# A change to a kernel

A Trainium2 kernel in raw Bass. Each change is traced through the code before it is run; then its result is given, and at the end why.

## The inputs

From the reference program:

~~~python
kernel_name = 'mk_xattn_ffn_d2_seqx_r4_86fa63'
~~~

The reference program's inputs, by name, type and shape:

~~~text
x: float32 [2, 1024, 256]
ctx_1024: float32 [2, 77, 256]
mask_Bx1x1xS2_ik0: int32 [2, 1, 1, 77]
L0_xattn_Wq: float32 [256, 256]
L0_xattn_bq: float32 [256]
L0_xattn_Wk: float32 [256, 256]
L0_xattn_bk: float32 [256]
L0_xattn_Wv: float32 [256, 256]
L0_xattn_bv: float32 [256]
L0_xattn_Wo: float32 [256, 256]
L0_xattn_bo: float32 [256]
L0_ffn_Wq: float32 [256, 1024]
L0_ffn_bq: float32 [1024]
L0_ffn_Wk: float32 [256, 1024]
L0_ffn_bk: float32 [1024]
L0_ffn_Wv: float32 [256, 1024]
L0_ffn_bv: float32 [1024]
L0_ffn_Wr: float32 [256, 16]
L0_ffn_br: float32 [16]
L0_ffn_Wo: float32 [256, 256]
L0_ffn_bo: float32 [256]
L1_ffn_w_router: float32 [256, 8]
L1_ffn_w1: float32 [8, 256, 1024]
L1_ffn_b1: float32 [8, 1024]
L1_ffn_w2: float32 [8, 1024, 256]
L1_ffn_b2: float32 [8, 256]
~~~

## The kernel

This version passes the check below. Parts that the changes do not touch are left out, as marked.

~~~python
from contextlib import ExitStack
import concourse.bass as bass
from concourse import mybir
ALU = mybir.AluOpType
ACT = mybir.ActivationFunctionType
AX = mybir.AxisListType
F32 = mybir.dt.float32
F32R = mybir.dt.float32r
BF16 = mybir.dt.bfloat16
I32 = mybir.dt.int32
U32 = mybir.dt.uint32
P = 128
B, S, D = 2, 1024, 256
KD = D // P
T = B * S // P
CH = 4
NC = T // CH
CW = CH * P
# ... lines 19 to 40 left out
class Link:
    def __init__(self, eng, sem):
        self.eng, self.sem, self.n, self.reg = eng, sem, 0, 0
    def __call__(self, ins, held=None):
# ... lines 45 to 47 left out
        if held is not None and not isinstance(self.reg, int):
# ... lines 49 to 58 left out
def cross_attention(nc, top, t, io):
    with ExitStack() as ctx:
        def sb(name, shape, dt=F32):
            return ctx.enter_context(nc.sbuf_tensor(name, shape, dt))
        def sem(name):
            return top.enter_context(nc.semaphore(name))
        NT = T // B
        W = B * P
# ... lines 67 to 69 left out
        x_all, ident = t["x_all"], t["ident"]
        xv = x_all[:].rearrange("p (b t) r -> p b t r", b=B)
        wk = sb("a_wk", [P, KD, KD, 2, P])
        wq, wv, wo = (sb(f"a_{n}", [P, KD, D]) for n in ("wq", "wv", "wo"))
# ... lines 74 to 98 left out
        psS = [ctx.enter_context(nc.psum_tensor(f"a_psS{m}", [P, 2, 512], F32)) for m in range(2)]
        psT = ctx.enter_context(nc.psum_tensor("a_psT", [P, 2, 512], F32))
        psX = ctx.enter_context(nc.psum_tensor("a_psX", [P, 2, W], F32))
        psQ = ctx.enter_context(nc.psum_tensor("a_psQ", [P, KD, W], F32))
# ... lines 103 to 114 left out
        (x_first, x_rest, w_in, c_in, v_in, warm, dve, pool_sem, var_ready, rstd_ready, xn_ready, bo_added, heads_ready,
         ident_ready, consts, keep_ready, k_ps, k_sb, kh_ready, kl_ready, v_ps, v_ready, vrep_ps,
# ... lines 117 to 124 left out
        def upto(eng, s, i, per, c):
            if not isinstance(i, int) or per * i + c > 0:
                eng.wait_ge(s, i * per + c)
        def reads(n):
            return min(n + 2, NT) + max(n - 2, 0) if isinstance(n, int) else n * 2
# ... lines 130 to 133 left out
        def _(sp):
# ... lines 135 to 164 left out
        def _(act):
# ... lines 166 to 169 left out
            act.dma_start(wq[:], io["xa_wq"]).then_inc(w_in, 16)
# ... lines 171 to 175 left out
            def copy_x(i, n):
                upto(act, xT_ps, i, 2, n + 1)
                act.copy(xnT[:], psX[:]).then_inc(x_read, 1)
            def query_high(i, n):
                upto(act, q_ps, i, 2, n + 1)
                upto(act, q_in, i, 2 * MOVES, MOVES * n)
                for m in range(KD):
                    ins = act.activation(qhi[:, m], psQ[:, m], ACT.Identity, bias=bq[:, m:m + 1], scale=1.0)
                ins.then_inc(q_hi, 1)
            def copy_h(i, n):
                upto(act, h_ps, i, 2, n + 1)
                act.copy(hT[:], psQ[:]).then_inc(h_sb, 1)
# ... lines 188 to 192 left out
            def normalise(i, n):
                upto(act, rstd_ready, i, 4, 2 * n + 2)
                upto(act, xT_ps, i, 2, n)
                for b in range(B):
                    xc = xv[:, b, 2 * i + n, 0:D] if isinstance(i, int) else \
# ... lines 198 to 220 left out
            def body(i):
                for g in range(2 * U):
                    c, u = divmod(g, U)
                    n = 2 * i + c if isinstance(i, int) else 2
                    if u == 0 and n >= 2:
                        copy_h(i, c - 2)
                    if not (isinstance(i, int) and 2 * U * i + g < LAG):
                        copy_p(i, g - LAG)
                    upto(act, sub_done, i, 2 * U, g + 1)
                    if u in BY_HEAD:
                        upto(act, pT_ps, i, 2 * U, g + 1 - U)
                        for head in range(HH):
                            a, j = divmod(head, GH)
                            ins = act.activation(pr[:, u, head * L:(head + 1) * L], psS[u % KD][:, a, j * L:(j + 1) * L],
# ... lines 235 to 254 left out
            token_tiles(0, 0, CH, lambda k: psS[0][:, k], 0)
            copy_p(end, -1)
            act.wait_ge(gx_ps, 2)
            token_tiles(1, 0, CH, lambda k: psS[1][:, k], 0)
            copy_h(end, -1)
            act.wait_ge(gx_ps, 3)
            for b in range(B):
                token_tiles(b, CH, NT - 1, lambda k: psS[k][:, b, 0:(NT - 1 - CH) * P], 1)
# ... lines 263 to 265 left out
        def _(pool):
# ... lines 267 to 288 left out
                half = slice((1 - a) * HP, (2 - a) * HP)
                link(pool.tensor_copy(fill[half], fills[half, a:a + 1]))
            pool.sem_inc(heads_ready, 1)
            link(pool.memset(ident[:], 0.0))
            pool.affine_select(out=ident[:], in_=ident[:], compare_op=ALU.not_equal, fill=1.0, base=0,
                               pattern=[[-1, P]], channel_multiplier=1).then_inc(ident_ready, 1)
            link(pool.memset(sel[:], 0.0))
            s3 = sel[:, 0:HL].rearrange("p (h l) -> p h l", h=HH)
            pool.affine_select(out=s3, in_=s3, compare_op=ALU.not_equal, fill=1.0, base=0,
                               pattern=[[0, HH], [-1, L]], channel_multiplier=1)
            link(pool.memset(vmask[:], 1.0))
            link(pool.affine_select(out=vmask[:], in_=vmask[:], compare_op=ALU.is_ge, fill=0.0, base=0,
                                    pattern=[[VR, VC], [-L, HH]], channel_multiplier=1))
            link(pool.affine_select(out=vmask[:], in_=vmask[:], compare_op=ALU.is_ge, fill=0.0, base=L - 1,
                                    pattern=[[-VR, VC], [L, HH]], channel_multiplier=-1))
            pool.memset(pr[:, :, HL:], 0.0).then_inc(consts, 1)
            power(0, 0)
            power(0, 1)
            pool.wait_ge(x_rest, 64)
            def body(i):
                for g in range(2 * U):
                    c, u = divmod(g, U)
# ... lines 311 to 316 stand in the diff
                                           ALU.add).then_inc(bo_added, 1)
                    if u == 1 and n + 2 < NT:
                        power(i, c + 2)
                    upto(pool, rs_ready, i, 2 * U, g + 1)
                    p3 = pr[:, u, 0:HL].rearrange("p (h l) -> p h l", h=HH)
                    pool.tensor_tensor(p3, p3, rs[:, u, :].unsqueeze(2).to_broadcast([P, HH, L]),
                                       ALU.mult).then_inc(pn_ready, 1)
                    if isinstance(i, int) and n == NT - 2:
                        (scale_queries, heads_constants, slot_constants, column_constants)[u]()
                    if isinstance(i, int) and n == NT - 1 and u == 1:
                        gate_power(0, 0, CH)
            def gate_power(at, first, last):
                pool.wait_ge(g_var, at + 1)
                r = grstd[:, :, first:last]
                pool.tensor_tensor(r, r, mhalf[:].unsqueeze(2).to_broadcast([P, B, last - first]),
                                   ALU.pow).then_inc(g_rstd, 1)
            def scale_queries():
                pool.wait_ge(gate_in, 16 * (2 + 2 * B))
                pool.tensor_scalar(bias_all[0:HD2, 0], bias_all[0:HD2, 0], HD2 ** -0.5, 0.0, ALU.mult, ALU.add)
                pool.wait_ge(fw_in, 16 * KD * NA)
                pool.tensor_scalar(fw[:, :, :, 0:HD2], fw[:, :, :, 0:HD2], HD2 ** -0.5, 0.0, ALU.mult, ALU.add)
            def heads_constants():
# ... lines 339 to 358 left out
            def column_constants():
# ... lines 360 to 362 left out
                pool.memset(t["g_warm"][:], 1.0)
# ... lines 364 to 377 left out
        def _(vec):
# ... lines 379 to 399 left out
            def query_low(i, n):
                upto(vec, q_hi, i, 2, n + 1)
                for m in range(KD):
                    ins = vec.scalar_tensor_tensor(qlo[:, m], psQ[:, m], bq[:, m:m + 1], qhi[:, m],
                                                   ALU.add, ALU.subtract)
                ins.then_inc(q_lo, 1)
            def add_output(i, n):
                upto(vec, o_ps, i, 2, n + 1)
                upto(vec, bo_added, i, 2, n + 1)
                xc = xv[:, :, 2 * i + n, 0:D] if isinstance(i, int) else \
                    xv[:, :, bass.ds(i * 2 + n, 1), 0:D].rearrange("p b a d -> p (b a) d")
                vec.tensor_tensor(xc, psX[:], xc, ALU.add).then_inc(x_read, 1)
# ... lines 412 to 421 left out
            variance(0, 0)
            link(vec.tensor_scalar(keep4[:], mask_i[:], 0, None, ALU.not_equal))
            link(vec.tensor_scalar(keep4[:], keep4[:], HD1 ** -0.5, None, ALU.mult))
            vec.tensor_scalar(drop[:], keep4[:], filled[:, 1:2], filled[:, 0:1], ALU.mult, ALU.add).then_inc(keep_ready, 1)
            normalise(0, 0)
            variance(0, 1)
            vec.wait_ge(k_ps, 1)
            for m in range(KD):
                for a in range(2):
                    ins = vec.scalar_tensor_tensor(kT[:, m, a], psS[m][:, a, 0:B * L].rearrange("p (b l) -> p b l", b=B),
                                                   bk[:, m, a:a + 1], keep4[:], ALU.add, ALU.mult)
            link(ins)
            vec.tensor_copy(khT[:], kT[:]).then_inc(k_sb, 1)
            vec.wait_ge(k_sb, 1)
            vec.wait_ge(warm, 2)
            for a in range(2):
                half = slice(a * HP, (a + 1) * HP)
                ins = vec.tensor_tensor(klT[half, :, a], kT[half, :, a], khT[half, :, a].bitcast(F32), ALU.subtract)
            link(ins)
            def masked_low(m):
                for a in range(2):
                    vec.tensor_tensor(kl[:, m, a], klT[:, m, a].unsqueeze(2).to_broadcast([P, B, GH, L]),
# ... lines 444 to 454 stand in the diff
            def value_block(i):
                b, m = divmod(i, KD)
                vec.wait_ge(vrep_ps, i + 1)
                vec.tensor_tensor(vblk[:, b, m].rearrange("p c (h d) -> p (c h) d", h=HH),
                                  wide(psT).rearrange("p (c d) -> p c d", d=HD1),
                                  vmask[:].rearrange("p c h -> p (c h)").unsqueeze(2)
                                  .to_broadcast([VR, VC * HH, HD1]), ALU.mult).then_inc(vblk_ready, 1)
            value_block(0)
            vec.wait_ge(x_rest, 64)
            def body(i):
                start = link.n
                if not isinstance(i, int):
                    link.reg = (i - 1) * per_pair
                for g in range(2 * U):
                    c, u = divmod(g, U)
                    n = 2 * i + c if isinstance(i, int) else 2
                    s4 = psS[u % KD][:, :, 0:GH * L].rearrange("p a (g l) -> p a g l", g=GH)
                    upto(vec, s_ps, i, 2 * U, g + 1)
                    most = mx[:, u].rearrange("p (a g) -> p a g", a=2)
                    if u in BY_HEAD:
                        vec.tensor_reduce(most, s4, AX.X, ALU.max, negate=True).then_inc(sub_done, 1)
                    else:
                        link(vec.tensor_reduce(most, s4, AX.X, ALU.max))
                        upto(vec, pT_ps, i, 2 * U, g + 1 - U)
# ... lines 479 to 490 stand in the diff
                        add_output(i, c - 2)
                    if u == 3 and n >= 2:
                        output_stats(i, c - 2)
                    if u == 3 and isinstance(i, int) and n == NT - 2:
                        gate_variance(0, CH, CH)
                return link.n - start
            def output_stats(i, n):
                at = i * 2 + n
                vec.wait_ge(x_read, reads(i * 2 + n + 2) + 1)
                for b in range(B):
                    vec.bn_stats(final[:, at + b * NF, :], x_all[:, at + b * NT, 0:D])
            def gate_variance(first, seen, last):
                for b in range(B):
                    for n in range(first, seen):
                        ins = vec.bn_aggr(t["mv"][:, b * NT + n, :], final[:, b * NF + n, :])
                link(ins)
                vec.tensor_scalar(grstd[:, :, first:last], gmv[:, :, first:last, 1], EPS, None,
                                  ALU.add).then_inc(g_var, 1)
            per_pair = 2 * (2 * U - len(BY_HEAD)) + 2 * 2
            body(0)
            with vec.Fori(1, NT // 2 - 1) as i:
                assert body(i) == per_pair
# ... lines 513 to 554 left out
        def _(pe):
            def transpose_x(i, n):
                upto(pe, xn_ready, i, 2, n + 1)
                for k in range(KD):
                    for b in range(B):
                        ins = pe.transpose(psX[:, k, b * P:(b + 1) * P], xn[:, b, k * P:(k + 1) * P], ident[:])
                ins.then_inc(xT_ps, 1)
            def query(i, n):
                for m in range(KD):
                    for k in range(KD):
                        ins = pe.matmul(psQ[:, m], wq[:, k, m * P:(m + 1) * P], xnT[:, k],
                                        start=(k == 0), stop=(k == KD - 1))
                ins.then_inc(q_ps, 1)
            def transpose_p(i, g):
                if isinstance(i, int) and i == g == 0:
                    pe.wait_ge(vblk_ready, U)
                upto(pe, pn_ready, i, 2 * U, g + 1)
                upto(pe, pT_sb, i, 2 * U, g)
                for c in range(VC):
                    ins = pe.transpose(wide(psT)[:, c * P:(c + 1) * P], pr[:, g % U, c * VR:(c + 1) * VR], ident[:])
                ins.then_inc(pT_ps, 1)
            def values(i, n, m):
                upto(pe, pT_sb, i, 2 * U, (n + 1) * U - (KD - 1 - m))
                for b in range(B):
                    for c in range(VC):
                        ins = pe.matmul(psQ[:, m, b * P:(b + 1) * P], vblk[:, b, m, c, :],
                                        pT[:, n % 2, m, c, b * P:(b + 1) * P], start=(c == 0), stop=(c == VC - 1))
                if m == KD - 1:
                    ins.then_inc(h_ps, 1)
            def output(i, n):
                for b in range(B):
                    for m in range(KD):
# ... lines 587 to 592 stand in the diff
                    for k in range(KD):
                        ins = pe.matmul(psS[m][:, a, 0:B * L].rearrange("p (b l) -> p b l", b=B), wk[:, k, m, a, :],
                                        ctxT[:, :, k, :], start=(k == 0), stop=(k == KD - 1))
            ins.then_inc(k_ps, 1)
            pe.wait_ge(ident_ready, 1)
            transpose_x(0, 0)
            pe.wait_ge(x_read, 1)
            pe.wait_ge(w_in, 32)
            query(0, 0)
            pe.wait_ge(v_in, 32)
            for b in range(B):
                for k in range(KD):
# ... lines 605 to 610 stand in the diff
                b, m = divmod(i, KD)
                if i:
                    pe.wait_ge(vblk_ready, i)
                for c in range(VC):
                    ins = pe.matmul(wide(psT)[:, c * P:(c + 1) * P],
                                    sel[:, c * VR:(c + 1) * VR], v_sb[:, b, m * P:(m + 1) * P], start=True, stop=True)
                ins.then_inc(vrep_ps, 1)
            repeat_values(0)
            transpose_x(0, 1)
            def body(i):
                for g in range(2 * U):
# ... lines 622 to 627 stand in the diff
                    if u == 0:
                        upto(pe, q_in, i, 2 * MOVES, MOVES * (c + 1))
                    upto(pe, exp_done if (g - 2) % U in BY_HEAD else sub_done, i, 2 * U, g - 1)
                    for a in range(2):
                        for part, q in ((kh, qs[c]), (kl, qf[c])):
                            ins = pe.matmul(psS[m][:, a, 0:GH * L], q[:, a, m, b * P:(b + 1) * P],
                                            part[:, m, a, b], start=(part is kh), stop=(part is kl))
                    ins.then_inc(s_ps, 1)
# ... lines 636 to 641 stand in the diff
                    if u == 0 and n + 1 < NT:
                        pe.wait_ge(x_read, reads(i * 2 + c))
                        upto(pe, h_sb, i, 2, c - 1)
                        query(i, c + 1)
                    if u == 1 and n >= 2:
                        pe.wait_ge(x_read, reads(i * 2 + c))
                        upto(pe, h_sb, i, 2, c - 1)
                        output(i, c - 2)
                    if u == 2 and n >= 1:
                        upto(pe, q_lo, i, 2, c + 2 if n + 1 < NT else c + 1)
                        upto(pe, h_sb, i, 2, c - 1)
                        values(i, c - 1, 0)
                    if u == 3 and n >= 1:
                        values(i, c - 1, 1)
                    if u == 3 and n + 2 < NT:
                        pe.wait_ge(x_read, reads(i * 2 + c) + (1 if n >= 2 else 0))
                        transpose_x(i, c + 2)
            iterations(pe, body)
            end = NT // 2
            transpose_p(end, -3)
            pe.wait_ge(x_read, reads(NT))
            pe.wait_ge(h_sb, NT - 1)
            output(end, -2)
            transpose_p(end, -2)
            def transpose_tile(ps, j):
                for k in range(KD):
                    ins = pe.transpose(ps(k), gxn[j][:, k * P:(k + 1) * P], ident[:])
                return ins
            pe.wait_ge(gx_ready, 1)
            for j in range(CH):
                ins = transpose_tile(lambda k: psS[0][:, k, j * P:(j + 1) * P], j)
            ins.then_inc(gx_ps, 1)
            values(end, -1, 0)
            transpose_p(end, -1)
            pe.wait_ge(gx_ready, 2)
            for j in range(CH):
                ins = transpose_tile(lambda k: psS[1][:, k, j * P:(j + 1) * P], CH + j)
            ins.then_inc(gx_ps, 1)
            values(end, -1, 1)
            pe.wait_ge(gx_ready, 3)
            pe.wait_ge(gx_sb, 2 * KD)
            late = NT - 1 - CH
            for j in range(B * late):
                ins = transpose_tile(lambda k: psS[k][:, j // late, j % late * P:(j % late + 1) * P], j)
            ins.then_inc(gx_ps, 1)
# ... lines 687 to 692 stand in the diff
                ins = transpose_tile(lambda k: psT[:, b, k * P:(k + 1) * P], 2 * CH - B + b)
            ins.then_inc(gx_ps, 1)
def choose_heads(nc, top, t, io):
    with ExitStack() as ctx:
        def sb(name, shape, dt=F32):
            return ctx.enter_context(nc.sbuf_tensor(name, shape, dt))
        def sem(name):
            return top.enter_context(nc.semaphore(name))
        ident, whead, bqk, bv = t["ident"], t["whead"], t["bqk"], t["bv"]
        fw, mean16, wr, br, bias_all = t["fw"], t["g_mean16"], t["g_wr"], t["g_br"], t["g_bias_all"]
        own_, under, below, code, ramp, off = (t["g_" + n] for n in ("own", "under", "below", "code", "ramp", "off"))
        NI, R = B * NA, B * H2
        head_col = sb("g_head_col", [1, NI], I32)
        dist, e, tmp, same, above = (sb(f"g_{n}", [R, H2]) for n in ("dist", "e", "tmp", "same", "above"))
        ntop, tot, mine, rank = (sb(f"g_{n}", [R, 1]) for n in ("ntop", "tot", "mine", "rank"))
        act8, pick = sb("g_act8", [R, NI]), sb("g_pick", [R, NI])
        biasT = sb("g_biasT", [R, 2, P])
        psG = ctx.enter_context(nc.psum_tensor("g_psG", [R, 512], F32))
        psE = ctx.enter_context(nc.psum_tensor("g_psE", [R, 512], F32))
        psC = ctx.enter_context(nc.psum_tensor("g_psC", [1, 512], F32))
        psB = ctx.enter_context(nc.psum_tensor("g_psB", [P, 2, 512], F32))
        psF = ctx.enter_context(nc.psum_tensor("g_psF", [P, 512], F32))
# ... lines 715 to 722 left out
        def _(act):
# ... lines 724 to 732 left out
        def _(pool):
# ... lines 734 to 737 left out
        def _(vec):
            link = Link(vec, dve)
            vec.wait_ge(logit_ps, 1)
            link(vec.tensor_tensor(dist[:], psG[:, 0:H2], br[:], ALU.add))
            vec.tensor_reduce(ntop[:], dist[:], AX.X, ALU.max, negate=True).then_inc(shifted, 1)
            vec.wait_ge(exp_done, 1)
            link(vec.reciprocal(tot[:], tot[:]))
            link(vec.tensor_scalar(dist[:], e[:], tot[:], None, ALU.mult))
            link(vec.tensor_tensor(tmp[:], dist[:], own_[:], ALU.mult))
            link(vec.tensor_reduce(mine[:], tmp[:], AX.X, ALU.add))
            link(vec.scalar_tensor_tensor(same[:], dist[:], mine[:], under[:], ALU.is_equal, ALU.mult))
            link(vec.scalar_tensor_tensor(above[:], dist[:], mine[:], same[:], ALU.is_gt, ALU.add))
            link(vec.tensor_reduce(rank[:], above[:], AX.X, ALU.add))
            vec.tensor_scalar(act8[:], rank[:].to_broadcast([R, NI]), NA - 0.5, None, ALU.is_lt).then_inc(act_ready, 1)
            vec.wait_ge(slot_ps, 1)
            vec.wait_ge(act_ready, 1)
            vec.scalar_tensor_tensor(pick[:], psE[:, 0:NI], 0.0, act8[:], ALU.is_equal, ALU.mult).then_inc(pick_ready, 1)
            vec.wait_ge(col_ps, 1)
            vec.tensor_tensor(head_col[:], psC[:, 0:NI], off[:], ALU.add).then_inc(col_ready, 1)
            vec.wait_ge(col_ready, 1)
            for i in range(0, NI - 2, 2):
                copy_head(vec, vec.tensor_copy, i)
            vec.wait_ge(bsel_ps, 1)
            vec.tensor_copy(bqk[:], psB[:, 0, 0:NI])
# ... lines 762 to 767 stand in the diff
            ins.then_inc(logit_ps, 1)
# ... lines 769 to 774 stand in the diff
            pe.wait_ge(pick_ready, 1)
            pe.matmul(psC[:, 0:NI], ramp[:, NI:NI + 1], pick[:], start=True, stop=True).then_inc(col_ps, 1)
# ... lines 777 to 784 stand in the diff
            return ctx.enter_context(nc.sbuf_tensor(name, shape, dt))
        def sem(name):
            return top.enter_context(nc.semaphore(name))
        x_all, ident, xnT = t["x_all"], t["ident"], t["xnT"]
        whead, bqk, bv = t["whead"], t["bqk"], t["bv"]
        NI = B * NA
        v_all, bo = sb("h_v_all", [P, NI, S // P, HD2]), sb("h_bo", [P, D])
        NQ = S // P
        KT = S // P
        HK = KT // 2
        QP = 2
        PER = NQ // QP
        NU = NI * NQ
        NG = NU // QP
        LAG = 3
        MOVES = 6 * 16
        hi = [sb(f"h_hi{i}", [P, CW], F32R) for i in range(2)]
        lo = [sb(f"h_lo{i}", [P, CW], F32R) for i in range(2)]
        qs = [sb(f"h_qs{i}", [P, S], F32R) for i in range(2)]
        kh = [sb(f"h_kh{i}", [P, S], F32R) for i in range(2)]
        kl = [sb(f"h_kl{i}", [P, S], F32R) for i in range(2)]
        vs = [sb(f"h_vs{i}", [P, KT, 2, HD2], F32R) for i in range(2)]
# ... lines 807 to 812 left out
        psS = [ctx.enter_context(nc.psum_tensor(f"h_psS{m}", [P, S], F32)) for m in range(2)]
        psT = [ctx.enter_context(nc.psum_tensor(f"h_psT{m}", [P, HK, P], F32)) for m in range(2)]
        psP = ctx.enter_context(nc.psum_tensor("h_psP", [P, 512], F32))
# ... lines 816 to 830 left out
        def place(eng, p, part):
            i, ch = divmod(p, 2)
            cols, low_half, high_half = slice(ch * CW, (ch + 1) * CW), slice(0, HD2), slice(HD2, P)
# ... lines 834 to 839 left out
        def _(sp):
# ... lines 841 to 851 left out
        def _(pool):
# ... lines 853 to 868 left out
        def _(act):
            def project(p, ps=psP):
# ... lines 871 to 896 left out
            for u in range(NU):
# ... lines 898 to 902 left out
                act.activation(pr[:, u % 4], psS[u % 2][:], ACT.Exp, bias=nmx[:, u:u + 1], scale=1.0,
# ... lines 904 to 924 left out
        def _(vec):
            def project(p, ps=psP):
# ... lines 927 to 950 left out
            for u in range(NU):
                i, q = divmod(u, NQ)
                vec.wait_ge(s_ps, u + 1)
                vec.tensor_reduce(nmx[:, u:u + 1], psS[u % 2][:], AX.X, ALU.max, negate=True).then_inc(max_ready, 1)
# ... lines 955 to 972 left out
        def _(pe):
            def project(p, piece, ps=psP):
                i, ch = divmod(p, 2)
                hf, k = divmod(piece, KD)
                if piece == 0 and ps is psP:
                    upto(pe, qk_lo, p)
                cols, at = slice(hf * CW // 2, (hf + 1) * CW // 2), i // NA * S + ch * CW
# ... lines 980 to 983 left out
            def transposes(u):
                for hf in range(2):
                    pe.wait_ge(pn_ready, u + 1)
                    upto(pe, pT_lo, 2 * u + hf - 1)
                    for k in range(HK):
                        ins = pe.transpose(psT[hf][:, k], pr[:, u % 4, (hf * HK + k) * P:(hf * HK + k + 1) * P], ident[:])
# ... lines 990 to 1002 left out
            for p, ps in ((0, psP), (1, psO)):
# ... lines 1004 to 1018 left out
            for u in range(NU):
# ... lines 1020 to 1024 left out
                for hf in range(2):
                    for part in (kh, kl):
                        ins = pe.matmul(psS[u % 2][:, hf * CW:(hf + 1) * CW], qs[i % 2][:, q * P:(q + 1) * P],
                                        part[i % 2][:, hf * CW:(hf + 1) * CW], start=(part is kh), stop=(part is kl))
                ins.then_inc(s_ps, 1)
                if u == 0:
                    for piece in range(2 * KD):
                        project(2, piece)
                if u < LAG:
                    for j in early[u]:
                        project_v(j)
                if u == LAG:
                    pe.wait_ge(v_sb, 2 * KT)
                ahead = 2 * i + 3 + q // 4
                if ahead >= 2 * NI:
                    ahead = None
                if ahead:
                    for piece in ((), (), (0, 1), (2, 3))[q % 4]:
                        project(ahead, piece)
                if u >= LAG:
                    transposes(u - LAG)
                if u >= 5:
                    values((u - 5) // 2, (u - 5) % 2)
            transposes(NU - 3)
            values(NG - 3, 1)
            transposes(NU - 2)
            values(NG - 2, 0)
            transposes(NU - 1)
# ... lines 1053 to 1058 stand in the diff
            return ctx.enter_context(nc.sbuf_tensor(name, shape, dt))
        def sem(name):
            return top.enter_context(nc.semaphore(name))
        x_all, ident, table = t["x_all"], t["ident"], t["table"]
        both, ctxs, wr = sb("c_both", [P, B, KD, RW]), sb("c_ctx", [L, B, D]), t["wr"]
        ctxT = both[:, :, :, 0:L]
        ctx_in = sem("c_ctx_in")
        stats = sb("c_stats", [P, 2, CH, 6])
        mv, rstd, oT, wo = t["mv"], t["rstd"], t["oT"], t["wo"]
        mhalf = sb("c_mhalf", [P, CH])
        mv4, rstd4, shift4 = x_all[:, :, D:D + 2], x_all[:, :, D + 1], x_all[:, :, D + 2]
        flat = t["xg"][:].rearrange("p g r -> p (g r)")
        xn = flat[:, 0:2 * CH * D].rearrange("p (s j d) -> p s j d", s=2, j=CH)
        xnT = flat[:, 2 * CH * D:2 * (CH * D + KD * CW)].rearrange("p (s k q) -> p s k q", s=2, k=KD)
        sq = sb("c_sq", [L, 2, CW])
        inner = sb("c_inner", [RW, 2, CW])
        spare = flat[:, 2 * (2 * CH * D):]
        e, first, rank, logit = (spare[:, i * T * NE:(i + 1) * T * NE].rearrange("p (t e) -> p t e", e=NE) for i in range(4))
        oh = sb("c_oh", [P, T + 1, NE], BF16)
        best, tot, low, wgt = (sb(f"c_{n}", [P, T]) for n in ("best", "tot", "low", "wgt"))
        before, ones = sb("c_before", [P, P], BF16), sb("c_ones", [P, P], BF16)
        numi, num = sb("c_numi", [P, P], I32), sb("c_num", [P, P])
# ... lines 1081 to 1096 left out
        psX = ctx.enter_context(nc.psum_tensor("c_psX", [P, KD, CW], F32))
        psH = [ctx.enter_context(nc.psum_tensor(f"c_psH{i}", [RW, CW], F32)) for i in range(2)]
# ... lines 1099 to 1118 left out
        def _(sp):
# ... lines 1120 to 1133 left out
        def _(pool):
# ... lines 1135 to 1170 left out
        def _(act):
            def copy_x(n):
# ... lines 1173 to 1175 left out
                act.copy(xnT[:, n % 2], psX[:]).then_inc(xT_sb, 1)
# ... lines 1177 to 1206 left out
        def _(vec):
# ... lines 1208 to 1247 left out
            vec.tensor_copy(mix[RA:, :, 1], ident[RA:RW, RA:RW].unsqueeze(1).to_broadcast([NE, B, NE]))
# ... lines 1249 to 1357 left out
        def _(pe):
# ... lines 1359 to 1369 left out
            def transpose(n):
# ... lines 1371 to 1373 left out
                for k in range(KD):
                    for j in range(CH):
                        ins = pe.transpose(psX[:, k, j * P:(j + 1) * P], xn[:, n % 2, j, k * P:(k + 1) * P], ident[:])
# ... lines 1377 to 1410 left out
            pe.wait_ge(ctx_in, 48)
            for b in range(B):
                for k in range(KD):
                    ins = pe.matmul(mix_in[:, b], ctxT[:, b, k, :], wrc[:, b, k], start=(k == 0), stop=(k == KD - 1))
            ins.then_inc(count_ps, 1)
            transpose(0)
            attended(5)
            hidden(0)
            attended(6)
            transpose(1)
            attended(7)
            hidden(1)
            pe.wait_ge(oh_ready, 2)
            route_update(0)
            output(0)
            transpose(2)
            hidden(2)
            route_update(1)
            output(1)
            transpose(3)
            hidden(3)
            route_update(2)
# ... lines 1433 to 1438 stand in the diff
            for i in range(T):
# ... lines 1440 to 1458 stand in the diff
            return ctx.enter_context(nc.sbuf_tensor(name, shape, dt))
        def sem(name):
            return top.enter_context(nc.semaphore(name))
        ident, table, xg, w2h, w2l = (t[n] for n in ("ident", "table", "xg", "w2h", "w2l"))
        t["w1h2"], t["w1l2"] = sb("w1h2", [P, KD * FF], F32R), sb("w1l2", [P, KD * FF], F32R)
        bias, dst, share, ready = (t[n] for n in ("bias", "dst", "share", "ready"))
        xn = t["oT"][:, 0:D]
        xh, xl = sb("e_xh", [P, KD, P], F32R), sb("e_xl", [P, KD, P], F32R)
        h = t["oT"][:, D:D + FF].rearrange("p (a f) -> p a f", a=2)
        hh, hl = sb("e_hh", [P, FB, P], F32R), sb("e_hl", [P, FB, P], F32R)
        psX = ctx.enter_context(nc.psum_tensor("e_psX", [P, KD, P], F32))
        psH = [ctx.enter_context(nc.psum_tensor(f"e_psH{i}", [P, 512], F32)) for i in range(2)]
        psT = [ctx.enter_context(nc.psum_tensor(f"e_psT{i}", [P, FB // 2, P], F32)) for i in range(2)]
        psY = ctx.enter_context(nc.psum_tensor("e_psY", [P, 512], F32))
        names = ("xn_s", "xT_ps", "xh_s", "xl_s", "h_ps", "h_sb", "hT_ps", "hh_s", "hl_s",
                 "y_ps", "y_s", "y_done", "out_s", "bias_free")
        (xn_ready, xT_ps, xh_ready, xl_ready, h_ps, h_sb, hT_ps, hh_ready, hl_ready, y_ps, y_sb,
         y_done, out_done, bias_free) = (sem("e_" + n) for n in names)
        in3, low1, low2 = (t[n] for n in ("in3", "low1", "low2"))
        block = ctx.enter_context(nc.Block())
        def upto(eng, s, n, per, c):
            if not isinstance(n, int):
# ... lines 1481 to 1499 left out
        def _(sp):
            for e in range(2, NE):
# ... lines 1502 to 1507 left out
                sp.wait_ge(low2, 2 * (e - 1))
# ... lines 1509 to 1513 left out
        def _(pool):
            most = pool.to_reg(B * S - 1)
            arrived(pool, t, 0)
            for g in range(1, 4):
                gather(pool, t, g)
            for g in range(4, NG):
                arrived(pool, t, g - 3)
                gather(pool, t, g)
                if 4 <= g < 6:
                    low_first(pool, t, 1, g - 4)
            arrived(pool, t, NG - 3)
            for hf in range(2):
                low_first(pool, t, 2, hf)
            for g in range(1, MT + 1):
                if g + 5 < TG:
                    arrived(pool, t, g + 5)
                if g + 7 < TG:
                    gather(pool, t, g + 7)
                if g < MT:
                    e = load(pool, g, NE - 1)
                    with pool.If(e < NE - 2):
                        before = load(pool, g - 1, NE - 1)
                        with pool.If(before < e):
# ... lines 1537 to 1542 stand in the diff
                    pool.wait_ge(y_done, g)
                    pool.indirect_dma_start(out=io["out"], out_offset=bass.IndirectOffsetOnAxis(
                        ap=dst[:, g - 1:g].bitcast(U32), axis=0), in_=xg[:, g - 1, 0:D], in_offset=None,
                        bounds_check=most, oob_is_err=False).then_inc(out_done, 16)
        @block.scalar
        def _(act):
            def normalise(g):
                upto(act, xT_ps, g, 1, 0)
                upto(act, ready, g, 1, 1)
                row = xg[:, bass.ds(g, 1), :].rearrange("p a r -> p (a r)")
                act.activation(xn[:], row[:, 0:D], ACT.Identity, bias=row[:, D + 2:D + 3],
                               scale=row[:, D + 1:D + 2]).then_inc(xn_ready, 1)
            def x_high(g):
                upto(act, xT_ps, g, 1, 1)
                upto(act, h_ps, g, 2, 0)
                act.copy(xh[:], psX[:]).then_inc(xh_ready, 1)
            def change(e, bounds=None):
                if e == 0:
                    normalise(0)
                    x_high(0)
                    normalise(1)
                    for hf in range(2):
# ... lines 1565 to 1587 left out
        def _(vec):
            def x_low(g):
                upto(vec, xh_ready, g, 1, 1)
                vec.tensor_tensor(xl[:], psX[:], xh[:], ALU.subtract).then_inc(xl_ready, 1)
            def finish(g):
# ... lines 1593 to 1595 left out
                vec.tensor_tensor(psY[:, 0:D], psY[:, 0:D], bias[:, bass.ds((e % NB) * (FF + D) + FF, D)],
                                  ALU.add).then_inc(y_sb, 1)
                upto(vec, y_sb, g, 1, 1)
                vec.scalar_tensor_tensor(row[:, 0:D], psY[:, 0:D], share[:, bass.ds(g, 1)], row[:, 0:D], ALU.mult,
# ... lines 1600 to 1613 left out
            def body(g, e, bounds=None):
# ... lines 1615 to 1622 left out
                if not isinstance(g, int):
# ... lines 1624 to 1634 left out
        def _(pe):
            second_at = pe.alloc_register("e_second_at")
            def transpose_x(g):
                upto(pe, xn_ready, g, 1, 1)
                upto(pe, xl_ready, g, 1, 0)
                for k in range(KD):
                    ins = pe.transpose(psX[:, k], xn[:, k * P:(k + 1) * P], ident[:])
                ins.then_inc(xT_ps, 1)
            def hidden(g, e):
                upto(pe, xl_ready, g, 1, 1)
                for hf in range(2):
                    upto(pe, h_sb, g, 2, 0)
                    for k in range(KD):
                        for n, (x_, w_) in enumerate(((xh, "w1h"), (xl, "w1h"), (xh, "w1l"))):
                            ins = pe.matmul(psH[hf][:], x_[:, k], halves(t[w_ + str(e % 3)][:])[:, k, hf],
                                            start=(k == 0 and n == 0), stop=(k == KD - 1 and n == 2))
                    ins.then_inc(h_ps, 1)
            def transpose_h(g):
                for hf in range(2):
                    upto(pe, h_sb, g, 2, hf + 1)
                    upto(pe, hl_ready, g, 2, 0)
                    for k in range(FB // 2):
                        ins = pe.transpose(psT[hf][:, k], h[:, hf, k * P:(k + 1) * P], ident[:])
                    ins.then_inc(hT_ps, 1)
            def output(g, at):
                upto(pe, hl_ready, g, 2, 2)
                for k in range(FB):
                    for n, (h_, w_) in enumerate(((hh, w2h), (hl, w2h), (hh, w2l))):
                        ins = pe.matmul(psY[:, 0:D], h_[:, k],
# ... lines 1664 to 1673 stand in the diff
                hidden(g, e)
                transpose_x(g + 1)
                if bounds:
                    bounds(3)
                if not isinstance(g, int):
                    output(g - 1, nc.s_assert_within(pe.snap(second_at), 0, FB * D))
                pe.reg_mov(second_at, e % 2 * FB * D)
                if bounds:
                    bounds(2)
                pe.wait_ge(low2, 2 * (e + 1))
                transpose_h(g)
            tiles(pe, change, body)
            output(load(pe, LAST, MT - 1, NE), (NE - 1) % 2 * FB * D)
def halves(w):
    return w.rearrange("p (k h f) -> p k h f", k=KD, h=2)
def half_second(x):
    return slice(x * FB * D // 2, (x + 1) * FB * D // 2)
def staged(t, e, x):
    return t["wst"][:, e % 2, KD * FF + x * FB * D // 2:KD * FF + (x + 1) * FB * D // 2]
def high_first(act, t, e, hf):
    act.wait_ge(t["in1"][e % 2], 16 * (e // 2 + 1))
    act.copy(halves(t[f"w1h{e % 3}"][:])[:, :, hf], halves(t["wst"][:, e % 2, 0:KD * FF])[:, :, hf]).then_inc(t["high1"], 1)
def low_first(pool, t, e, hf):
    pool.wait_ge(t["high1"], 2 * e + hf + 1)
# ... lines 1698 to 1702 left out
def low_second(vec, t, e, x):
    vec.wait_ge(t["high2"], 2 * e + x + 1)
    vec.tensor_tensor(t["w2l"][:, e % 2, half_second(x)], staged(t, e, x), t["w2h"][:, e % 2, half_second(x)],
                      ALU.subtract).then_inc(t["low2"], 1)
# ... lines 1707 to 1720 left out
def program(nc, io):
    with ExitStack() as top:
        def sb(name, shape, dt=F32):
            return top.enter_context(nc.sbuf_tensor(name, shape, dt))
        t = {"x_all": sb("x_all", [P, T, ROW]), "ident": sb("ident", [P, P])}
# ... lines 1726 to 1731 left out
        for name in ("c_in", "high1", "low1", "high2", "low2"):
            t[name] = top.enter_context(nc.semaphore(name))
        for name in ("in1", "in2"):
            t[name] = [top.enter_context(nc.semaphore(f"{name}_{i}")) for i in range(2)]
# ... lines 1736 to 1738 left out
        with ExitStack() as attention:
# ... lines 1740 to 1742 left out
            with ExitStack() as choice:
                R = B * H2
                for name, shape, dt in (("fw", [P, KD, H2, 3 * HD2], F32), ("g_mean16", [P, KD, B, H2], F32),
# ... lines 1746 to 1749 left out
                                        ("g_off", [1, B * NA], F32), ("g_warm", [P, 512], BF16)):
# ... lines 1751 to 1754 left out
        for name, shape, dt in (("wst", [P, 2, WE], F32), ("w1h0", [P, KD * FF], F32R), ("w1l0", [P, KD * FF], F32R),
# ... lines 1756 to 1802 left out
~~~

## The check

Each version is built for the chip and then run in the instruction-level simulator with its race detector on. The run must end, and the outputs must be finite and agree with the reference within bounds. A version can fail by a data race, a semaphore race, a deadlock, NaN or inf, wrong values, a read of memory that it has not written, or a refusal by the build. The simulator fills memory that was never written with NaN and refuses most reads of bytes that still belong to an earlier tile.

## Change 1, to the kernel above

~~~diff
--- before.py
+++ after.py
@@ -311,6 +311,8 @@
                     n = 2 * i + c if isinstance(i, int) else 2
                     if u == 0:
                         upto(pool, xn_ready, i, 2, c + 1)
+                        if isinstance(i, int) and n == 0:
+                            pool.wait_ge(kl_ready, 2 * KD)
                         xc = xv[:, :, 2 * i + c, 0:D] if isinstance(i, int) else \
                             xv[:, :, bass.ds(i * 2 + c, 1), 0:D].rearrange("p b a d -> p (b a) d")
                         pool.tensor_tensor(xc, xc, bo[:].unsqueeze(1).to_broadcast([P, B, D]),
@@ -444,11 +446,11 @@
                                       own4[:, a].unsqueeze(1).unsqueeze(3).to_broadcast([P, B, GH, L]),
                                       ALU.mult).then_inc(kl_ready, 1)
             masked_low(0)
+            query_low(0, 0)
             vec.wait_ge(v_in, 32)
             vec.wait_ge(v_ps, 1)
             vec.tensor_tensor(v_sb[:], psT[0:L, 0, :].rearrange("p (b d) -> p b d", b=B),
                               bv[0:L].unsqueeze(1).to_broadcast([L, B, D]), ALU.add).then_inc(v_ready, 1)
-            query_low(0, 0)
             normalise(0, 1)
             masked_low(1)
             vec.wait_ge(consts, 1)
@@ -479,12 +481,12 @@
                         vec.tensor_tensor(pr[:, u, 0:HL].rearrange("p (a g l) -> p a g l", a=2, g=GH), s4,
                                           most.unsqueeze(3).to_broadcast([P, 2, GH, L]),
                                           ALU.subtract).then_inc(sub_done, 1)
+                    if n == 0 and isinstance(i, int) and u < 3:
+                        value_block(u + 1)
                     if u == 1 and n + 1 < NT:
                         query_low(i, c + 1)
                     if not (isinstance(i, int) and 2 * U * i + g == 0):
                         sums(i, g - 1)
-                    if n == 0 and isinstance(i, int) and u < 3:
-                        value_block(u + 1)
                     if u == 0 and n + 2 < NT:
                         variance(i, c + 2)
                     if u == 2 and n >= 2:
@@ -587,6 +589,9 @@
                         ins = pe.matmul(psX[:, b], hT[:, m, b * P:(b + 1) * P], wo[:, m, :],
                                         start=(m == 0), stop=(m == KD - 1))
                 ins.then_inc(o_ps, 1)
+            def unread(n):
+                for _ in range(n):
+                    pe.matmul(psS[0][:, 0, 512 - P:], wq[:, 0, 0:P], wq[:, 0, 0:P], start=True, stop=True)
             pe.wait_ge(c_in, 32)
             for m in range(KD):
                 for a in range(2):
@@ -605,6 +610,7 @@
                     ins = pe.matmul(psT[0:L, 0, b * D:(b + 1) * D], ctxT[:, b, k, :], wv[:, k, :],
                                     start=(k == 0), stop=(k == KD - 1))
             ins.then_inc(v_ps, 1)
+            unread(5)
             pe.wait_ge(consts, 1)
             pe.wait_ge(v_ready, 1)
             def repeat_values(i):
@@ -622,6 +628,10 @@
                     c, u = divmod(g, U)
                     b, m = divmod(u, KD)
                     n = 2 * i + c if isinstance(i, int) else 2
+                    if n == 0 and isinstance(i, int) and u == 0:
+                        unread(6)
+                    if n == 0 and isinstance(i, int) and u == 2:
+                        unread(3)
                     if n == 0 and isinstance(i, int) and u < 2:
                         pe.wait_ge(kh_ready, u + 1)
                         pe.wait_ge(kl_ready, 2 * (u + 1))
@@ -636,6 +646,8 @@
                     if not (isinstance(i, int) and 2 * U * i + g < LAG):
                         transpose_p(i, g - LAG)
                     if n == 0 and isinstance(i, int) and u < 3:
+                        if u == 1:
+                            unread(3)
                         repeat_values(u + 1)
                     if n == 1 and isinstance(i, int) and u == 0:
                         pe.wait_ge(x_rest, 64)
@@ -687,6 +699,7 @@
             pe.wait_ge(h_sb, NT)
             pe.wait_ge(x_read, reads(NT) + 1)
             output(end, -1)
+            unread(10)
             pe.wait_ge(gx_ready, 4)
             pe.wait_ge(pT_sb, U * NT)
             for b in range(B):
@@ -762,6 +775,10 @@
             vec.tensor_copy(bv[0:HD2], psB[0:HD2, 1, 0:NI])
         @block.tensor
         def _(pe):
+            def unread(n):
+                for _ in range(n):
+                    pe.matmul(psF[:], t["g_warm"][:, 0:P], t["g_warm"][:], start=True, stop=True)
+            unread(3)
             for k in range(KD):
                 ins = pe.matmul(psG[:, 0:H2], mean16[:, k].rearrange("p b h -> p (b h)"), wr[:, k, :],
                                 start=(k == 0), stop=(k == KD - 1))
@@ -769,6 +786,7 @@
             pe.transpose(psB[0:R, 0, 0:P], bias_all[:, 0], ident[:])
             pe.transpose(psB[0:R, 1, 0:HD2], bias_all[0:HD2, 1], ident[0:HD2, 0:HD2]).then_inc(biasT_ps, 1)
             pe.matmul(psE[:, 0:NI], ident[0:R, 0:R], code[:].rearrange("p b s -> p (b s)"), start=True, stop=False)
+            unread(8)
             pe.wait_ge(act_ready, 1)
             pe.matmul(psE[:, 0:NI], below[:].rearrange("p b h -> p (b h)"), act8[:], start=False,
                       stop=True).then_inc(slot_ps, 1)
@@ -777,8 +795,7 @@
             pe.wait_ge(biasT_sb, 1)
             pe.matmul(psB[:, 0, 0:NI], biasT[:, 0], pick[:], start=True, stop=True)
             pe.matmul(psB[0:HD2, 1, 0:NI], biasT[:, 1, 0:HD2], pick[:], start=True, stop=True).then_inc(bsel_ps, 1)
-            for _ in range(7):
-                pe.matmul(psF[:], t["g_warm"][:, 0:P], t["g_warm"][:], start=True, stop=True)
+            unread(9)
 def gated_attention(nc, top, t, io):
     with ExitStack() as ctx:
         def sb(name, shape, dt=F32):
@@ -1053,6 +1070,8 @@
             values(NG - 2, 1)
             values(NG - 1, 0)
             values(NG - 1, 1)
+            for _ in range(4):
+                pe.matmul(psP[:, 0:P], ident[:], ident[:], start=True, stop=True)
 def context_mlp(nc, top, t, io):
     with ExitStack() as ctx:
         def sb(name, shape, dt=F32):
@@ -1433,6 +1452,11 @@
             output(2)
             route_update(3)
             output(3)
+            def unread(n):
+                for _ in range(n):
+                    pe.matmul(psX[:, 0], t["w1h0"][:, 0:P], t["w1h0"][:, 0:CW], start=True, stop=True)
+            pe.wait_ge(t["high1"], 1)
+            unread(8)
             pe.wait_ge(consts, 2)
             pe.wait_ge(oh_ready, 3)
             pe.matmul(counts, before[:], oh[:], start=True, stop=False)
@@ -1440,19 +1464,19 @@
                 ins = pe.matmul(counts[:, i + 1:], ones[:], oh[:, i].unsqueeze(1).to_broadcast([P, T - i, NE]),
                                 start=False, stop=(i == T - 1))
             ins.then_inc(count_ps, 1)
-            pe.wait_ge(t["high1"], 1)
-            for _ in range(18):
-                pe.matmul(psX[:, 0], t["w1h0"][:, 0:P], t["w1h0"][:, 0:CW], start=True, stop=True)
+            unread(24)
             pe.wait_ge(sent_ready, 1)
             for i in range(T):
                 if i % CH == 0:
                     pe.wait_ge(here_ready, i // CH + 1)
                 ins = pe.matmul(inverse, here[:, i], sent[:, i], start=(i == 0), stop=(i == T - 1))
             ins.then_inc(inv_ps, 1)
+            unread(7)
             pe.wait_ge(sent_ready, 2)
             for i in range(T):
                 ins = pe.matmul(shares_in, here[:, i], shared[:, i], start=(i == 0), stop=(i == T - 1))
             ins.then_inc(inv_ps, 1)
+            unread(10)
 def experts(nc, top, t, io):
     with ExitStack() as ctx:
         def sb(name, shape, dt=F32):
@@ -1537,6 +1561,7 @@
                             e = load(pool, g, NE - 3, 1)
                             for x in range(1, NE - 2):
                                 with pool.If(e == x):
+                                    pool.wait_ge(low2, 2 * (x + 1))
                                     for hf in range(2):
                                         low_first(pool, t, x + 2, hf)
                 with pool.If(load(pool, TG + g - 1, MT) > g - 1):
@@ -1664,10 +1689,15 @@
                                         w_[:].rearrange("p a w -> p (a w)")[:, bass.ds(at + k * D, D)],
                                         start=(k == 0 and n == 0), stop=(k == FB - 1 and n == 2))
                 ins.then_inc(y_ps, 1)
+            def unread(n):
+                for _ in range(n):
+                    pe.matmul(psY[:], t["w1h0"][:, 0:P], t["w1h0"][:, 0:512], start=True, stop=True)
             def change(e, bounds=None):
                 if e == 0:
+                    unread(3)
                     bounds(1)
                     transpose_x(0)
+                    unread(5)
                     bounds(2)
                 pe.wait_ge(low1, 2 * (e + 1))
             def body(g, e, bounds=None):
~~~

### Trace

1. The hunks, in diff order:
   - Pool body: at i=0, n=0 a wait `kl_ready >= 2*KD` precedes the `bo` add on `x_all`.
   - Vector prologue: `query_low(0, 0)` moves ahead of the `v_in`/`v_ps` waits (psQ, qhi, qlo, q_lo).
   - Vector body: `value_block(u + 1)` moves ahead of `query_low` and `sums` (psT, vblk, vblk_ready).
   - PE cross attention: `unread(n)` writes `psS[0][:, 0, 512 - P:]` from `wq`. Calls are 5 after `v_ps`, 6 at u=0, 3 at u=2, 3 before `repeat_values(2)`, and 10 after `output(end, -1)`.
   - PE choose_heads: `unread` on psF with 3, 8 and 9 calls (the 9 replace 7).
   - PE gated attention: four matmuls into `psP[:, 0:P]` at the end.
   - PE context: the 18 matmuls into `psX[:, 0]` become 8, 24, 7 and 10, and the `high1` wait moves up.
   - Experts: pool waits `low2 >= 2*(x+1)`; PE writes psY 3 and 5 times at e=0.

2. Pool wait, KD=2, value 4. `masked_low(0)` and `masked_low(1)` each give two increments, all before vector's `body(0)`. Could the vector need pool work that comes after this wait? Between `masked_low(0)` and `body(0)` vector waits on `v_in`, `v_ps`, `consts`, `vrep_ps` and `x_rest`. Pool increments `consts` in its prologue, and PE's `v_ps` needs no pool body work. No printed cycle forms.

3. Moved `query_low(0, 0)`. It waits `q_hi >= 1`, which ACT gives after `q_ps >= 1`. PE reaches `query(0, 0)` after `ident_ready`, `x_read >= 1` and `w_in >= 32`. None of these needs `v_ready`, so the move is live. PE overwrites psQ in `query(0, 1)` only after `upto(pe, q_in, ...)`, which counts the query moves. Their issue lines are left out.

4. Moved `value_block`. At g=0 vector waits `vrep_ps >= 2`; PE gives it in `repeat_values(1)`, after `vblk_ready >= 1` from `value_block(0)`. At g=1, `repeat_values(2)` waits `vblk_ready >= 2`, given by vector at g=0. At g=2 PE needs the completion count for tile 0 to be 1, then `vblk_ready >= 3` from vector g=1. The tail calls `transpose_p(end, -3)` to `-1` match LAG=3, so no `transpose_p` runs in g=0..2 to collide on psT. Neither `query_low(0, 1)` nor `sums` is needed by these repeats. The chain moves forward each time.

5. `unread` operands: `wq` is F32 [P, 2, 256], slice 128x128, and PE has waited `w_in >= 32`. The output is 128 fp32 columns, 384..511, of the first bank of psS[0]. Each psS[m] is [P, 2, 512] fp32, two banks. psT adds two, psX (2x256 fp32) one, psQ one: all 8 banks are in use. The scratch therefore shares a bank with live data. `start=True` clears the bits of that bank, but no psS[0] accumulation group is open at any call, so sums survive. The exact width `GH * L` is left out; the last calls show the bank issue without it.

6. Question: is `unread(5)` ordered after the vector's reads of psS[0]? Vector, after `k_ps >= 1`, reads `psS[m][:, a, 0:B * L]`; for m=0, a=0 that is bank 0. After `k_ps` PE waits on `ident_ready`, `xn_ready >= 1` (normalise(0,0), issued before the kT reads), `x_read >= 1` (ACT's copy), `w_in` and `v_in`. None follows the kT reads. The bank can be written by PE during a vector read, over all four quadrants.

7. `unread(6)` at u=0 comes after `v_ready >= 1`. Vector increments that after its kT operations, and the Trainium skill describes the VectorE queue as strict FIFO, so this call is ordered after them.

8. `unread(3)` at u=1: PE has raised `s_ps` to 1 for tile 0 in psS[0], then to 2 for tile 1 in psS[1]. Its waits since are `kh_ready >= 2`, `kl_ready >= 4`, `vblk_ready >= 1` and `x_read >= 2`. Vector, after `s_ps >= 1`, runs `tensor_reduce(most, s4, ...)` over `psS[0][:, :, 0:GH*L]`. No PE wait before this `unread(3)` names `sub_done`. `vblk_ready >= 2`, which would follow tile 0's vector reads, is inside `repeat_values(2)`, after the call. The same bank is open again. At u=2, `unread(3)` comes after that `vblk_ready >= 2`, so vector's tile 0 reads are finished; ACT's read exists only if 0 is in BY_HEAD, which is left out.

9. `unread(10)` at the tail has printed widths. NT = 16/2 = 8, late = 8-1-4 = 3. PE writes `psS[k][:, j // late, ...]`, columns 0..383, and raises `gx_ps` to 3. ACT waits `gx_ps >= 3` and its `token_tiles` reads `psS[k][:, b, 0:(NT - 1 - CH) * P]`, columns 0..383. With k=0, b=0 that is bank 0 of psS[0]. PE then waits `h_sb >= NT`, whose last increment `copy_h(end, -1)` precedes ACT's `gx_ps` 3 wait, and `x_read >= reads(NT) + 1`, which concerns psX. It runs `output`, then `unread(10)` into columns 384..511 of that bank. `gx_ready >= 4` comes only afterwards. Nothing orders ACT's reads against the ten writes.

10. Do disjoint columns excuse steps 6, 8 and 9? Byte ranges do not overlap in step 9. The Trainium skill's PSUM page says a TensorE write and a ScalarE or VectorE access on one bank and quadrant at once raise `PSUM_COLLISION`, even at disjoint columns, and advises guarding by bank x quadrant rather than address. The columns do not excuse it.

11. choose_heads: psF is its own bank with no printed reader. `unread(8)` sits between the two psE matmuls but clears only psF's bits, so the psE sum survives. `g_warm` is filled by pool in the earlier cross-attention code.

12. Gated tail: `psP` takes projections whose results feed scores long finished; its exact last reader is left out. Context: psX was copied by ACT for `transpose(3)`, and `hidden(3)` precedes the new calls. `high1 >= 1` covers half 0 of `w1h0`, columns 0..511 with FF=1024. psX[:, 0] is one bank of 512. These lean partly on left-out lines, the hidden `xT_sb` wait among them.

13. Experts: the psY writes come before any `output`, and the next psY group begins with `start=True`. Pool's `low2 >= 2*(x+1)` is what PE also needs for tile g of expert x; pool has already issued gather g+7 by then, and vector's `low_second` waits on `high2`. No cycle shows in printed lines.

14. The order changes and waits hold. The first fault met is `unread(5)` against the kT reads of psS[0] bank 0, repeated at u=1 and, with exact widths, at `unread(10)` against ACT's tile copies. The forecast is a PSUM bank conflict that no semaphore orders. The remaining doubt is whether the check judges by bank or by byte, since the columns are kept apart.

Verdict before the run: it fails with a data race (chance of passing: 40 in 100).

### Result

The version failed with a data race.

~~~text
PsumBankConflict: PSUM bank conflict (core 0): PE WRITE(a_psS0) and the earlier DVE READ(a_psS0) both use PSUM bank 0, partitions 0-31, and nothing orders them: the earlier instruction is DVE instruction #21 and engine PE is only synchronized with DVE instructions through #14.
Prior Instruction I-781 : DVE TensorScalarPtr wait:S[a_k_ps]>=1 out=[dt.float32@a_kT_set:[[616, 128], [1, 154]]] in=[dt.float32@a_psS0_set:[[1024, 128], [1, 154]], dt.float32@a_bk_set:[[4, 128], [1, 1]], dt.float32@a_keep4_set:[[154, 128], [1, 154]]] op0=AluOpType.add reverse0=False op1=AluOpType.mult reverse1=False apply_transpose=False is_tensor_scalar_addr=False is_scalar_tensor_tensor=True is_tensor_tensor_scan=False negate_second_output=False 
Current Instruction I-1332 :  PE Matmult out=[dt.float32@a_psS0_set+384:[[1024, 128], [1, 128]]] in=[dt.float32@a_wq_set:[[512, 128], [1, 128]], dt.float32@a_wq_set:[[512, 128], [1, 128]]] start_tensor_calc=True stop_tensor_calc=True tile_size=(128, 128) tile_position=(0, 0) 
~~~

## Trying a fix

Step 6 found it: DVE #21, I-781, reads `a_psS0` bank 0 for `kT`, and I-1332 is the first matmul of `unread(5)`; PE has seen DVE only through #14. Steps 8 and 9 name the same slip at u=1 and `unread(10)`. Scratch banks without a pending reader mend all.

~~~diff
--- before.py
+++ after.py
@@ -590,7 +590,7 @@
                                         start=(m == 0), stop=(m == KD - 1))
                 ins.then_inc(o_ps, 1)
-            def unread(n):
+            def unread(n, ps=psX):
                 for _ in range(n):
-                    pe.matmul(psS[0][:, 0, 512 - P:], wq[:, 0, 0:P], wq[:, 0, 0:P], start=True, stop=True)
+                    pe.matmul(ps[:, 0, 0:P], wq[:, 0, 0:P], wq[:, 0, 0:P], start=True, stop=True)
             pe.wait_ge(c_in, 32)
             for m in range(KD):
@@ -630,5 +630,5 @@
                     n = 2 * i + c if isinstance(i, int) else 2
                     if n == 0 and isinstance(i, int) and u == 0:
-                        unread(6)
+                        unread(6, psS[0])
                     if n == 0 and isinstance(i, int) and u == 2:
                         unread(3)
@@ -700,5 +700,5 @@
             pe.wait_ge(x_read, reads(NT) + 1)
             output(end, -1)
-            unread(10)
+            unread(10, psQ)
             pe.wait_ge(gx_ready, 4)
             pe.wait_ge(pT_sb, U * NT)
~~~

`psX` is free after `x_read >= 1` until `transpose_x(0, 1)`, and after `x_read >= 2` until `transpose_x(0, 2)`. The call at u=0 keeps `psS[0]`, ordered by `v_ready`. At the tail `h_sb >= NT` covers the last read of `psQ`. No wait is added, so no new deadlock arises. What remains is a second fault hidden by the first, perhaps in the context stage, whose views of PSUM are left out, or a late reuse of `wq`. Chance of passing: 77 in 100.

The patched version passed the check.

The run confirms that no unordered bank access is left that the check reports; the patched version was not run on a chip. The patch cures the fault: the scratch writes go to banks whose readers PE has already waited for. It adds no wait and keeps all call counts. The call at u=2 moves to psX too, and `unread(6)` now writes columns 0..127; the scores write columns `0:GH * L` of that bank with `start=True` before `tensor_reduce` reads those same columns. No hunk was tested alone.

## Why change 1 failed

The deciding rule is on the Trainium skill's PSUM page: two different engines must not access one bank and 32-partition quadrant at once, even at disjoint columns. In the kernel before the change, PE wrote `psS[0]` next for the scores, after `kh_ready` and `kl_ready`.

On a chip, overlap would raise `PSUM_COLLISION` and can corrupt the read. Whether the timings would meet there is not run.

The trace in hindsight. The forecast was right. Step 6 decided it, naming the same writer, reader and bank.

Steps 8 and 9 named two further writes that no printed wait orders, which the message does not report; the line that gives `kh_ready`, on which step 8 leans, is left out. The patched version has neither: at u=1 it writes psX, after `x_read >= 2`, and at the tail psQ, after `h_sb >= NT`. That the old writes would be reported is likely, not run.

The result settles step 14's doubt: the checker judges by bank and quadrant, since columns 0..153 and 384..511 do not overlap. The closings of steps 3 and 12 leaned partly on left-out lines, among them the query moves, the `psP` reader and the `xT_sb` wait. Step 2's list of the vector's waits is not complete: it omits `q_hi` in the moved `query_low(0, 0)`, which step 3 traces, and whatever `normalise(0, 1)` waits for, whose lines are left out.

To carry over. When filler matmuls are added to unused columns of a live PSUM bank, check that every DVE or ACT access, read or write, to that bank and quadrant is ordered before or after them, not just the accesses to those columns.
